# A change to a kernel

A Trainium2 kernel in raw Bass. Each change is traced through the code before it is run; then its result is given, and at the end why.

## The inputs

From the reference program:

~~~python
kernel_name = 'mk_decoder_preln_d1_seqx_r8_9a05ab'
~~~

The reference program's inputs, by name, type and shape:

~~~text
x: float32 [4, 256, 256]
ctx_512: float32 [4, 256, 64]
L0_attn_Wq: float32 [256, 1024]
L0_attn_Wk: float32 [256, 2048]
L0_attn_Wv: float32 [256, 2048]
L0_attn_Wb: float32 [256, 16]
L0_attn_Wa: float32 [256, 8]
L0_attn_A_log: float32 [8]
L0_attn_dt_bias: float32 [8]
L0_attn_conv_q_w: float32 [1024, 1, 4]
L0_attn_conv_k_w: float32 [2048, 1, 4]
L0_attn_conv_v_w: float32 [2048, 1, 4]
L0_attn_Wg: float32 [256, 1024]
L0_attn_norm_w: float32 [128]
L0_attn_Wo: float32 [1024, 256]
L0_xattn_Wq: float32 [64, 64]
L0_xattn_Wk: float32 [64, 64]
L0_xattn_gamma_raw: float32 []
L0_ffn_gate_w: float32 [8, 256]
L0_ffn_base_gate_up: float32 [256, 1408]
L0_ffn_base_down: float32 [704, 256]
L0_ffn_expert_gate_up: float32 [8, 256, 1408]
L0_ffn_expert_down: float32 [8, 704, 256]
~~~

## The kernel

This version passes the check below. Parts that the changes do not touch are left out, as marked.

~~~python
from contextlib import ExitStack
import numpy as np
import concourse.bass as bass
from concourse import mybir
F32 = mybir.dt.float32
ALU = mybir.AluOpType
ACT = mybir.ActivationFunctionType
P = 128
BATCH, SEQ, HID = 4, 256, 256
T = BATCH * SEQ
KT_H = HID // P
TT_N = T // P
HEADS, DH = 8, 128
STEPS = 64
# ... lines 15 to 21 stand in the diff
TOPK = int(SEQ * 0.3)
# ... lines 23 to 29 stand in the diff
def mask_table():
    j = np.arange(P)[:, None]
    i = np.arange(P)[None, :]
    out = {"ident": (i == j), "ones": np.ones((P, P)), "strict": (i > j)}
    t = np.arange(P)[:, None]
    out["cum"] = (t <= i // 2) & (t < STEPS)
    out["rest"] = (t > i // 2) & (t < STEPS)
    out["even"] = i == 2 * t
    out["odd"] = i == 2 * t + 1
# ... lines 39 to 50 stand in the diff
    c[:, 5] = -0.5
    c[:, 6] = 0.5
    c[:, 8:] = np.arange(8)
    out["scal"] = c
# ... lines 55 to 58 left out
MASK_AT = {}
# ... lines 60 to 64 left out
def some(v):
    return not isinstance(v, int) or v > 0
# ... lines 67 to 99 stand in the diff
    def mask(name, rows=P):
        at, n = MASK_AT[name]
        return masks[0:rows, at:at + n]
    ident, ones = mask("ident"), mask("ones")
# ... lines 104 to 112 left out
    rows = sb("rows", [STEPS, 2, HEADS])
# ... lines 114 to 116 left out
    scal = sb("scal", [P, HEADS, 4, BC])
# ... lines 118 to 124 left out
    kT = [sb(f"kT{i}", [P, BATCH, CH, MU]) for i in range(2)]
    qE = [sb(f"qE{i}", [P, BATCH, CH, STEPS]) for i in range(2)]
    vtok = [sb(f"vtok{i}", [P, BATCH, CH, DH]) for i in range(2)]
# ... lines 128 to 130 left out
    kraw = sb("kraw", [P, 2 * T])
    qraw = sb("qraw", [P, T])
    vraw = sb("vraw", [P, 2 * T])
# ... lines 134 to 139 stand in the diff
    osq = sb("osq", [P, T])
    sq = [osq[:, i * 512:(i + 1) * 512] for i in range(2)]
    gm = sb("gm", [STEPS, BC, STEPS])
    dx = sb("dx", [P, BC, STEPS])
# ... lines 144 to 162 stand in the diff
    simout = flat[2]
    simw = [sb(f"simw{i}", [P, SEQ]) for i in range(2)]
    m8 = sb("m8", [P, 8])
    thr = t["thr"]
# ... lines 167 to 184 left out
    ctx_used = sem("ctx_used")
    sim_out = sem("sim_out")
    sim_in0 = sem("sim_in0")
    sim_in1 = sem("sim_in1")
    topk_step = sem("topk_step")
# ... lines 190 to 201 left out
    proj_done = sem("proj_done")
# ... lines 203 to 205 left out
    silu_done = sem("silu_done")
# ... lines 207 to 214 left out
    beta_step = sem("beta_step")
    kn_done = sem("kn_done")
    osums_done = sem("osums_done")
    factor_done = sem("factor_done")
# ... lines 219 to 234 stand in the diff
    u_done = sem("u_done")
    o_mm = sem("o_mm")
# ... lines 237 to 241 left out
    kt_copied = sem("kt_copied")
    og_step = sem("og_step")
    wo_mm = sem("wo_mm")
# ... lines 245 to 248 left out
    wo_in = [wo_in0, wo_in1]
    raised = {"pe": [o_mm, oss_mm, u_mm, wo_mm], "dve": [acc_done, og_step], "act": [osq_done]}
# ... lines 251 to 258 stand in the diff
                if some(h):
                    pe.wait_ge(sums_done, 6 * h - 1 + i)
# ... lines 261 to 288 left out
    def b_free(pe, idx, h):
        if idx >= 4:
            kind, k = ITEMS[idx - 4]
            pe.wait_ge(left[kind], PER_HEAD[kind] * h + k + 1)
# ... lines 293 to 313 stand in the diff
        sp.dma_start(wqk[:, 0:CTX], dram["Wcq"]).then_inc(ctx_in, 16)
        sp.dma_start(wqk[:, CTX:2 * CTX], dram["Wck"]).then_inc(ctx_in, 16)
# ... lines 316 to 319 left out
        sp.dma_start(rows[:, 0, :], dram["A_log"].rearrange("(a n) -> a n", a=1).to_broadcast([STEPS, HEADS])).then_inc(small_in, 16)
        sp.dma_start(rows[:, 1, :], dram["dt_bias"].rearrange("(a n) -> a n", a=1).to_broadcast([STEPS, HEADS])).then_inc(small_in, 16)
# ... lines 322 to 325 left out
        for i in range(4):
            if some(8 + i):
                sp.wait_ge(ctx_used, 8 + i)
# ... lines 329 to 357 stand in the diff
        pe.wait_ge(ctx_in, 48)
        for i in range(11):
            bank = bankC[i % 2]
            if some(i - 1):
                pe.wait_ge(ctx_used, i - 1)
# ... lines 363 to 379 left out
    def context_copies(act):
        dst = [hT[:, 0:512], hT[:, 512:T], wqkT, qcT[:, 0:512], qcT[:, 512:T], kcT[:, 0:512], kcT[:, 512:T]] \
            + [simout[:, i * 512:(i + 1) * 512] for i in range(4)]
        for i, d in enumerate(dst):
            act.wait_ge(ctx_mm, i + 1)
            rows_, cols = d.shape[0], d.shape[1]
            nc.scalar.activation(d, bankC[i % 2][0:rows_, 0:cols], ACT.Copy).then_inc(ctx_used, 1)
    def tensor_program(pe):
        mm = nc.tensor.matmul
# ... lines 389 to 437 left out
        def norm(A, i):
            pe.wait_ge(sq_done, 6 * A.h + i + 1)
            a_free(pe, "norm", i, A.h)
            for c in range(4):
                last = mm(bankA[norm_bank(i)][:, c:c + 1], sq[i % 2][:, c * P:(c + 1) * P], ones[:, 0:1], start=True, stop=True)
# ... lines 443 to 491 stand in the diff
            h, par = C.h, C.par
            if ph == 0 and c > 0:
                for b in range(BATCH):
                    if some(12 * h + 4 * c):
# ... lines 496 to 498 left out
            if ph == 1:
                if c > 0:
                    if some(4 * h + c):
                        pe.wait_ge(o_done, 4 * h + c)
                elif not isinstance(h, int) or h > 0:
# ... lines 504 to 514 stand in the diff
                pe.wait_ge(u_done, 4 * h + c + 1)
                if c == 0:
# ... lines 517 to 533 left out
        def out_proj(C):
            pe.wait_ge(og_step, C.h + 2)
            pe.wait_ge(osums_done, C.h + 1)
            for n in range(4):
# ... lines 538 to 540 left out
                for k in range(2):
                    tile = 2 * n + k
                    last = mm(bankC[n % 2][:, k * HID:(k + 1) * HID], og[:, tile * P:(tile + 1) * P], wo[C.par][:, :],
                              start=True, stop=True)
# ... lines 545 to 575 stand in the diff
                    gates(B)
# ... lines 577 to 585 stand in the diff
        act.wait_ge(masks_in, 16)
        context_copies(act)
# ... lines 588 to 591 left out
        a(rstd[:, :], lnv[:, :], ACT.Exp, scale=-0.5).then_inc(rstd_done, 1)
# ... lines 593 to 610 left out
        def evac(A, p):
# ... lines 612 to 617 left out
            a(y[p % 2][:, :, :].rearrange("p b t -> p (b t)"), bankA[proj_bank(p)][:, :], ACT.Copy,
              scale=cwh[A.par][:, cb, 3:4]).then_inc(evac_done, 1)
        def silu(A, p):
# ... lines 621 to 631 left out
            dst = {0: kraw, 1: kraw, 2: qraw, 3: vraw, 4: vraw}[p // 2]
# ... lines 633 to 646 left out
        def decays(A, these):
            nc.scalar.preload_act_table_set(LN_EXP)
            for i in these:
# ... lines 650 to 656 left out
                dst = (dx if i < 2 else ex)[:, (i % 2) * 8:(i % 2 + 1) * 8, :]
# ... lines 658 to 666 left out
        def out_square(C, head):
            act.wait_ge(o_done, 4 * C.h + 4)
            act.wait_ge(oss_mm, C.h + 1)
            act.wait_ge(norm_mm, 6 * head + 6)
            a(osq[:, :], oT[:, :, :].rearrange("p b t -> p (b t)"), ACT.Square).then_inc(osq_done, 1)
        def keep_k(B):
            for b in range(BATCH):
                if b == 0:
                    act.wait_ge(silu_done, 10 * B.h + 10)
                if b == 0 and (not isinstance(B.h, int) or B.h >= 2):
                    act.wait_ge(ks_mm, 3 * (B.h - 1))
                    act.wait_ge(b_mm, B_ITEMS * (B.h - 1))
# ... lines 679 to 701 stand in the diff
                act.wait_ge(o_mm, 4 * C.h + c + 2)
                if c == 0:
                    act.wait_ge(og_step, C.h + 1)
                    act.wait_ge(osq_done, C.h + 1)
                a(oT[:, :, c * STEPS:(c + 1) * STEPS], bankC[1][:, 0:BATCH * STEPS].rearrange("p (b t) -> p b t", b=BATCH),
# ... lines 707 to 734 stand in the diff
                    silu(A, slot - 1)
                if B and slot == 10:
# ... lines 737 to 745 stand in the diff
        dve.wait_ge(x_in, 16)
        for n in range(TT_N):
# ... lines 748 to 752 left out
        for n in range(TT_N):
            v.tensor_scalar(xn[:, n, :], acc[:, n, :], mv[:, n, 0:1], rstd[:, n:n + 1], ALU.subtract, ALU.mult).then_inc(xn_done, 1)
# ... lines 755 to 775 left out
        def conv(A, p):
# ... lines 777 to 779 left out
            for k in range(1, CONV):
# ... lines 781 to 784 left out
                if k < 3:
                    if some(2 * ROUNDS * A.h + 2 * p + k - 1):
                        dve.wait_ge(topk_step, 2 * ROUNDS * A.h + 2 * p + k - 1)
                if k == 1 and p == 0:
                    dve.wait_ge(sim_in[A.par], 16 * (A.use + 1))
                v.scalar_tensor_tensor(out=y[p % 2][:, :, k:], in0=src[:, :, 0:SEQ - k], scalar=cwh[A.par][:, cb, 3 - k:4 - k],
                                       in1=y[p % 2][:, :, k:], op0=ALU.mult, op1=ALU.add).then_inc(conv_step, 1)
        def topk(A, k):
# ... lines 793 to 799 stand in the diff
                ins = v.match_replace(out=w, in_to_replace=m8[:, :], in_values=w, imm_value=-3.0e38)
            ins.then_inc(topk_step, 1)
        def norm_sum(A, i):
            dve.wait_ge(norm_mm, 6 * A.h + i + 1)
            bank = bankA[norm_bank(i)][:, 0:4]
            if i < 4:
                if i == 0 and some(A.h):
                    dve.wait_ge(kn_done, A.h)
                v.tensor_scalar(ksum[:, 4 * i:4 * i + 4], bank, 1e-24, None, ALU.max).then_inc(sums_done, 1)
            else:
                v.tensor_scalar(qn[:, :, (i - 4) * 4:(i - 3) * 4][:, A.h, :], bank, 1e-24, DH * EPS, ALU.max, ALU.mult).then_inc(sums_done, 1)
        def fold_beta(A):
            if some(A.h):
                dve.wait_ge(dm_done, 2 * A.h)
# ... lines 814 to 825 stand in the diff
            if kind == "gram":
                if b == 0:
                    dve.wait_ge(dm_done, 2 * B.h + 2)
                v.tensor_tensor(aT[:, b, :, :].rearrange("p c (t j) -> p (c t) j", j=2), bank.rearrange("p (t j) -> p t j", j=2),
                                dx[:, b * CH:(b + 1) * CH, :].rearrange("p c (n a) -> p (c n) a", a=1).to_broadcast([P, CH * STEPS, 2]),
                                ALU.mult).then_inc(at_done, 1)
            elif kind == "qk":
                if b == 0 and (not isinstance(B.h, int) or B.h >= 2):
                    if some(4 * (B.h - 1)):
                        dve.wait_ge(o_mm, 4 * (B.h - 1) + 1)
                v.tensor_tensor(mq[B.par][:, b, :, :].rearrange("p c n -> p (c n)"), bank[:, 0:CH * STEPS],
                                dm[:, b * CH:(b + 1) * CH, :].rearrange("p c n -> p (c n)"), ALU.mult).then_inc(qk_used, 1)
            elif kind == "kend":
                if b == 0:
                    dve.wait_ge(sh_done, B.h + 1)
                v.tensor_tensor(kend[:, b, :, :], bank.rearrange("p (c n) -> p c n", c=CH),
# ... lines 842 to 850 stand in the diff
            if ph == 0 and c > 0:
                if some(3 * h + c):
                    dve.wait_ge(ks_mm, 3 * h + c)
                for b in range(BATCH):
                    v.scalar_tensor_tensor(out=R[:, b, :], in0=bankC[0][:, b * P:(b + 1) * P],
                                           scalar=sh[par][:, 0, b * CH + c:b * CH + c + 1], in1=vtok[par][:, b, c, :],
                                           op0=ALU.mult, op1=ALU.add).then_inc(r_done, 1)
# ... lines 858 to 881 left out
        def out_add(E):
            dve.wait_ge(factor_done, E.h + 1)
            for n in range(4):
                dve.wait_ge(wo_mm, 4 * E.h + n + 2)
                for k in range(2):
                    tile = 2 * n + k
                    last = v.scalar_tensor_tensor(out=acc[:, tile, :], in0=bankC[n % 2][:, k * HID:(k + 1) * HID],
                                                  scalar=factor[:, tile:tile + 1], in1=acc[:, tile, :], op0=ALU.mult, op1=ALU.add)
                last.then_inc(acc_done, 1)
        def step(A, B, C, E):
# ... lines 892 to 914 stand in the diff
                    norm_sum(A, slot - 6)
# ... lines 916 to 929 stand in the diff
        g.tensor_scalar(scal[:, :, 0, :], scal[:, :, 0, :], -1.0, None, ALU.mult).then_inc(scal_done, 1)
# ... lines 931 to 948 left out
        def out_rms(E):
            pool.wait_ge(osums_done, E.h + 1)
            g.tensor_tensor(factor[:, :], factor[:, :], minus_half.to_broadcast([P, TT_N]), ALU.pow).then_inc(factor_done, 1)
        def decays(A):
            h = A.h
            pool.wait_ge(dexp_done, 4 * h + 2)
            if some(4 * h):
                pool.wait_ge(qk_used, 4 * h)
            g.tensor_tensor(dm[:, :, :], dx[:, :, :], mask("seen").rearrange("p (a n) -> p a n", a=1).to_broadcast([P, BC, STEPS]),
                            ALU.mult).then_inc(dm_done, 1)
# ... lines 959 to 966 stand in the diff
            if not isinstance(h, int) or h >= 2:
# ... lines 968 to 972 left out
            g.tensor_copy(sh[A.par][:, 3, :], beta_n[:, :]).then_inc(sh_done, 1)
        def q_decay(A):
            for i in range(2):
                pool.wait_ge(silu_done, 10 * A.h + 5 + i)
                if i == 0:
                    pool.wait_ge(dexp_done, 4 * A.h + 4)
                    if not isinstance(A.h, int) or A.h >= 2:
                        if some(4 * (A.h - 1)):
# ... lines 981 to 1001 stand in the diff
FT = -(-FF // P)
FT_ROWS = [min(P, FF - k * P) for k in range(FT)]
# ... lines 1004 to 1006 left out
def feed_forward(nc, t, dram):
    sb, sem, acc, thr = t["sb"], t["sem"], t["acc"], t["thr"]
# ... lines 1009 to 1012 left out
    at, _ = MASK_AT["ident"]
    ident = masks[:, at:at + P]
    at, _ = MASK_AT["scal"]
# ... lines 1016 to 1029 left out
    idx = sb("f_idx", [P, TT_N, 8], mybir.dt.uint32)
# ... lines 1031 to 1036 left out
    slot = sb("f_slot", [P, 2, TT_N], mybir.dt.uint32)
# ... lines 1038 to 1042 left out
    back = [sb(f"f_back{i}", [P, HID]) for i in range(4)]
# ... lines 1044 to 1046 left out
    aT = sb("f_actT", [P, 2, FT, P])
# ... lines 1048 to 1101 left out
    def sync_program(sp):
# ... lines 1103 to 1111 left out
        for e in range(WAYS):
# ... lines 1113 to 1124 left out
            full = FT - 1
# ... lines 1126 to 1135 left out
        for par in range(2):
# ... lines 1137 to 1151 left out
    def tensor_program(pe):
        mm = nc.tensor.matmul
# ... lines 1154 to 1190 left out
        def gate_up(job, xt, e, part):
            for c in (2 * part, 2 * part + 1):
                at = (c % 2) * FF + (c // 2) * FFH
# ... lines 1194 to 1198 left out
        def base(job, n):
# ... lines 1200 to 1206 left out
        def turn_job(job, par, e, products, turn=None):
# ... lines 1208 to 1210 left out
            for half in range(2):
# ... lines 1212 to 1218 left out
                for k in range(3 * half, 3 * half + 3):
                    rows = FT_ROWS[k]
# ... lines 1221 to 1233 left out
            for k in range(FT):
                rows = FT_ROWS[k]
# ... lines 1236 to 1264 left out
        a(am, simb, ACT.Sigmoid, scale=1.0 / 16).then_inc(f_sig, 1)
# ... lines 1266 to 1287 left out
        def copy_t(job, par, turn=None):
# ... lines 1289 to 1299 left out
        def turn_job(job, par, turn=None):
# ... lines 1301 to 1482 left out
        t["sem"] = lambda name: ctx.enter_context(nc.semaphore(name))
        t["banks"] = [ctx.enter_context(nc.psum_tensor(f"bank{i}", [P, 512], F32)) for i in range(8)]
        keep = lambda name, shape, dt=F32: ctx.enter_context(nc.sbuf_tensor(name, shape, dt))
# ... lines 1486 to 1488 left out
            t["sb"] = lambda name, shape, dt=F32: first.enter_context(nc.sbuf_tensor(name, shape, dt))
# ... lines 1490 to 1519 left out
def kernel(**inputs):
# ... lines 1521 to 1534 left out
    dram["masks"] = nc.dram_tensor("in_masks", table.shape, F32, kind="ExternalInput").ap()
# ... lines 1536 to 1542 left out
~~~

## The check

Each version is built for the chip and then run in the instruction-level simulator with its race detector on. The run must end, and the outputs must be finite and agree with the reference within bounds. A version can fail by a data race, a semaphore race, a deadlock, NaN or inf, wrong values, a read of memory that it has not written, or a refusal by the build. The simulator fills memory that was never written with NaN and refuses most reads of bytes that still belong to an earlier tile.

## Change 1, to the kernel above

~~~diff
--- before.py
+++ after.py
@@ -15,7 +15,9 @@
 CH = SEQ // STEPS
 MU = 2 * STEPS
 BC = BATCH * CH
-LEVELS = 6
+NB = 16
+BLOCKS = MU // NB
+SLAB = BLOCKS * (NB * MU + NB)
 CONV = 4
 EPS = 1e-5
 CTX = 64
@@ -23,7 +25,6 @@
 ROUNDS = -(-TOPK // 8)
 LN_EXP = "natural_log_exp_and_others"
 K_PROJ = 10
-B_ITEMS = 20 + 12 * (LEVELS - 1) + 8
 EXPERTS = 8
 JOBS = 2 * T // P + EXPERTS - 1
 SLOT_TILES = JOBS + JOBS % 2
@@ -39,12 +40,8 @@
     tt = np.arange(STEPS)[None, :]
     out["upto"] = t <= tt
     out["seen"] = t // 2 <= tt
-    out["neg0t"] = (i == j).astype(float) - ((j % 2 == 0) & (i == j + 1))
-    for lv in range(1, LEVELS + 1):
-        s = 2 ** lv
-        rows, cols = j, i
-        off = (rows // (2 * s) == cols // (2 * s)) & ((rows // s) % 2 == 1) & ((cols // s) % 2 == 0)
-        out[f"neg{lv}"] = (i == j).astype(float) - off
+    odd = np.arange(STEPS)[None, :] // NB
+    out["below"] = t // NB == 2 * odd + 1
     c = np.zeros((P, 16))
     c[:, 3] = EPS
     c[:, 4] = 1.0
@@ -67,33 +64,28 @@
 class Head:
     def __init__(self, h, par, use):
         self.h, self.par, self.use = h, par, use
-def run_heads(eng, step):
+def run_heads(step):
     head = lambda h: Head(h, h % 2, h // 2) if 0 <= h < HEADS else None
-    for s in range(4):
+    for s in range(HEADS + 3):
         step(head(s), head(s - 1), head(s - 2), head(s - 3))
-    with eng.Fori(0, HEADS // 2 - 2) as m:
-        step(Head(2 * m + 4, 0, m + 2), Head(2 * m + 3, 1, m + 1), Head(2 * m + 2, 0, m + 1), Head(2 * m + 1, 1, m))
-        step(Head(2 * m + 5, 1, m + 2), Head(2 * m + 4, 0, m + 2), Head(2 * m + 3, 1, m + 1), Head(2 * m + 2, 0, m + 1))
-    for s in range(HEADS, HEADS + 3):
-        step(None, head(s - 1), head(s - 2), head(s - 3))
 def b_items():
-    out = []
+    out = [("gram", b) for b in range(BATCH)]
     for b in range(BATCH):
-        out += [("gram", b), ("qk", b), ("vtok", b)]
-    out += [("x1", b) for b in range(BATCH)]
-    for lv in range(1, LEVELS + 1):
-        out += [("p", (lv - 1) * BATCH + b) for b in range(BATCH)]
-        out += [("xt", (lv - 1) * BATCH + b) for b in range(BATCH)]
-        if lv < LEVELS:
-            out += [("x", (lv - 1) * BATCH + b) for b in range(BATCH)]
-    out += [("kend", b) for b in range(BATCH)]
-    assert len(out) == B_ITEMS
+        out += [("qk", b), ("vtok", b)]
+    for kind in LEVEL_KINDS:
+        if kind == "t64":
+            out += [("kend", b) for b in range(BATCH)]
+        out += [(kind, u) for u in range(4 if kind == "x16" else 2)]
     return out
+LEVEL_KINDS = ("p16", "t16", "x16", "p32", "t32", "x32", "p64", "t64")
 ITEMS = b_items()
-QK_END = max(i for i, (kind, _) in enumerate(ITEMS) if kind == "qk") + 1
-V_END = max(i for i, (kind, _) in enumerate(ITEMS) if kind == "vtok") + 1
-PRE = 4 * BATCH
-PER_HEAD = {k: sum(1 for kind, _ in ITEMS if kind == k) for k in ("gram", "qk", "kend", "vtok", "x1", "p", "x", "xt")}
+B_ITEMS = len(ITEMS)
+AT = {item: i for i, item in enumerate(ITEMS)}
+QK_END = AT["qk", BATCH - 1] + 1
+V_END = AT["vtok", BATCH - 1] + 1
+PRE = 3 * BATCH
+PER_HEAD = {k: sum(1 for kind, _ in ITEMS if kind == k) for k in dict(ITEMS)}
+LEVEL_SLOT = {5: ("p16",), 6: ("t16",), 7: ("x16",), 8: ("p32",), 9: ("t32",), 10: ("x32",), 11: ("p64",)}
 def attention(nc, ctx, t, dram):
     sb, sem = t["sb"], t["sem"]
     masks = sb("masks", [P, MASK_W])
@@ -134,6 +126,7 @@
     ksum = sb("ksum", [P, BC])
     kn = sb("kn", [P, BC])
     beta_n = sb("beta_n", [P, BC])
+    minus_beta = sb("minus_beta", [P, BC])
     qn = sb("qn", [P, HEADS, TT_N])
     factor = sb("factor", [P, TT_N])
     kend = sb("kend", [P, BATCH, CH, DH])
@@ -144,19 +137,27 @@
     ex = sb("ex", [P, BC, STEPS])
     dm = sb("dm", [P, BC, STEPS])
     aT = sb("aT", [P, BATCH, CH, MU])
-    X = sb("X", [P, BATCH, CH, MU])
-    XT = sb("XT", [P, BATCH, CH, MU])
-    Pn = sb("Pn", [P, BATCH, CH, MU])
-    TT = sb("TT", [P, BATCH, CH, MU])
+    TT = [sb(f"TT{i}", [P, BATCH, CH, MU]) for i in range(2)]
+    x0 = sb("x0", [P, BC, STEPS])
+    xt0 = sb("xt0", [P, BC, STEPS])
+    P16 = sb("P16", [P, BC, MU])
+    X1 = sb("X1", [P, BC, STEPS])
+    P32 = sb("P32", [P, BC, NB * 2])
+    XP = X1
+    blk = sb("blk", [P, NB, NB])
+    inv = sb("inv", [P, 2, NB, NB])
+    term = sb("term", [P, 56])
+    a_rows = nc.dram_tensor("a_rows", (BC * SLAB,), F32, kind="Internal").ap()
+    inverses = nc.dram_tensor("inverses", (P, 2 * NB * NB), F32, kind="Internal").ap()
     R = sb("R", [P, BATCH, DH])
-    U = sb("U", [P, BATCH, DH])
+    U = R
     S = sb("S", [P, BATCH, DH])
     oT = sb("oT", [P, BATCH, SEQ])
     og = oT[:, :, :].rearrange("p b t -> p (b t)")
     bankA, bankB, bankC = t["banks"][0:2], t["banks"][2:6], t["banks"][6:8]
     zs = vraw[0:STEPS, 0:BC * 24].rearrange("p (n c) -> p n c", c=24)
     zt = vraw[0:STEPS, 512:512 + 768].rearrange("p (i n) -> p i n", i=3)
-    flat = [w[:, :, :, :].rearrange("p b c n -> p (b c n)") for w in (X, XT, Pn)]
+    flat = [w[:, :, :, :].rearrange("p b c n -> p (b c n)") for w in (aT, TT[0], TT[1])]
     hT, kcT = flat[0][0:CTX, 0:T], flat[0][0:CTX, T:2 * T]
     qcT, ctok = flat[1][0:CTX, 0:T], flat[1][:, T:T + 512]
     wqk, wqkT = flat[1][0:CTX, T + 512:T + 640], flat[1][0:CTX, T + 640:T + 768]
@@ -219,16 +220,27 @@
     qe_done = sem("qe_done")
     b_mm = sem("b_mm")
     at_done = sem("at_done")
-    diag0 = sem("diag0")
-    diag1 = sem("diag1")
-    gram_used = sem("gram_used")
     qk_used = sem("qk_used")
     kend_done = sem("kend_done")
     vtok_done = sem("vtok_done")
-    x1_used = sem("x1_used")
-    p_used = sem("p_used")
-    x_used = sem("x_used")
-    xt_used = sem("xt_used")
+    p16_done = sem("p16_done")
+    t16_done = sem("t16_done")
+    x16_done = sem("x16_done")
+    p32_done = sem("p32_done")
+    t32_done = sem("t32_done")
+    x32_done = sem("x32_done")
+    p64_done = sem("p64_done")
+    tt_done = sem("tt_done")
+    tt_zero = sem("tt_zero")
+    zeros_done = sem("zeros_done")
+    a_out = sem("a_out")
+    blk_in = sem("blk_in")
+    inv_step = sem("inv_step")
+    inv_done = sem("inv_done")
+    inv_out = sem("inv_out")
+    x0_in = sem("x0_in")
+    xt0_in = sem("xt0_in")
+    tt_in = sem("tt_in")
     ks_mm = sem("ks_mm")
     r_done = sem("r_done")
     u_mm = sem("u_mm")
@@ -251,8 +263,8 @@
     def raise_once(eng, who):
         for n in raised[who]:
             eng.sem_inc(n, 1)
-    left = {"gram": at_done, "qk": qk_used, "kend": kend_done, "vtok": vtok_done, "x1": x1_used,
-            "p": p_used, "x": x_used, "xt": xt_used}
+    left = {"gram": at_done, "qk": qk_used, "kend": kend_done, "vtok": vtok_done, "p16": p16_done, "t16": t16_done,
+            "x16": x16_done, "p32": p32_done, "t32": t32_done, "x32": x32_done, "p64": p64_done, "t64": tt_done}
     def a_free(pe, kind, i, h):
         if kind == "decay":
             if i < 2:
@@ -293,21 +305,6 @@
         elif not isinstance(h, int) or h > 0:
             kind, k = ITEMS[idx - 4 + B_ITEMS]
             pe.wait_ge(left[kind], PER_HEAD[kind] * (h - 1) + k + 1)
-    def diag(which, eng, B, b):
-        mine, k = (diag0, b) if b < BATCH // 2 else (diag1, b - BATCH // 2)
-        eng.wait_ge(at_done, 4 * B.h + b + 1)
-        which.tensor_tensor(aT[:, b, :, :], aT[:, b, :, :], mask("strict").rearrange("p (a n) -> p a n", a=1).to_broadcast([P, CH, MU]),
-                            ALU.mult).then_inc(mine, 1)
-        eng.wait_ge(mine, 6 * B.h + 3 * k + 1)
-        which.tensor_tensor(aT[:, b, :, :], aT[:, b, :, :], ident.rearrange("p (a n) -> p a n", a=1).to_broadcast([P, CH, MU]),
-                            ALU.add).then_inc(mine, 1)
-        eng.wait_ge(mine, 6 * B.h + 3 * k + 2)
-        if not isinstance(B.h, int) or B.h > 0:
-            eng.wait_ge(b_mm, B_ITEMS * B.h)
-        else:
-            eng.wait_ge(sim_out, 64)
-        which.tensor_tensor(XT[:, b, :, :], aT[:, b, :, :], mask("neg0t").rearrange("p (a n) -> p a n", a=1).to_broadcast([P, CH, MU]),
-                            ALU.mult).then_inc(mine, 1)
     def sync_program(sp):
         sp.dma_start(ctok.rearrange("p (n d) -> p n d", d=CTX),
                      dram["ctx"].rearrange("b s d -> (b s) d").rearrange("(n p) d -> p n d", p=P)).then_inc(ctx_in, 16)
@@ -329,29 +326,57 @@
             sp.dma_start(dram["sim"][2 * i:2 * i + 2].rearrange("n p m -> p n m"),
                          simout[:, i * 512:(i + 1) * 512].rearrange("p (n m) -> p n m", n=2)).then_inc(sim_out, 16)
         sp.wait_ge(sim_out, 64)
+        slabs = a_rows.rearrange("(n x) -> n x", x=SLAB)[:, 0:MU * MU].rearrange("n (r i) -> r n i", i=MU)
+        blocks = a_rows.rearrange("(p x) -> p x", x=SLAB // BLOCKS)[:, 0:NB * MU].rearrange("p (r i) -> p r i", i=MU)[:, :, 0:NB]
+        back = inverses.rearrange("(n q) (k r i) -> q k r n i", q=BLOCKS, k=2, i=NB)
+        def gather(B):
+            for b in range(BATCH):
+                sp.wait_ge(at_done, 4 * B.h + b + 1)
+                sp.dma_start(slabs[:, b * CH:(b + 1) * CH, :], aT[:, b, :, :]).then_inc(a_out, 16)
+            sp.wait_ge(a_out, 64 * (B.h + 1))
+            sp.dma_start(blk[:, :, :], blocks).then_inc(blk_in, 16)
+        def scatter(B):
+            sp.wait_ge(inv_done, B.h + 1)
+            sp.dma_start(inverses, inv[:, :, :, :].rearrange("p k r i -> p (k r i)")).then_inc(inv_out, 16)
+            sp.wait_ge(inv_out, 16 * (B.h + 1))
+            if B.h == 0:
+                sp.wait_ge(zeros_done, 1)
+            else:
+                sp.wait_ge(b_mm, B_ITEMS * (B.h - 1) + AT["p16", 1] + 1)
+                sp.wait_ge(t16_done, 2 * B.h)
+            sp.wait_ge(tt_zero, B.h + 1)
+            for q in range(0, BLOCKS, 2):
+                rows_, at = slice(q * NB, (q + 1) * NB), q // 2 * NB
+                sp.dma_start(x0[rows_, :, at:at + NB], back[q, 1]).then_inc(x0_in, 16)
+            for q in range(1, BLOCKS, 2):
+                rows_, at = slice(q * NB, (q + 1) * NB), q // 2 * NB
+                sp.dma_start(xt0[rows_, :, at:at + NB], back[q, 0]).then_inc(xt0_in, 16)
+            for q in range(0, BLOCKS, 2):
+                rows_ = slice(q * NB, (q + 1) * NB)
+                sp.dma_start(TT[B.par][rows_, :, :, rows_].rearrange("p b c n -> p (b c) n"), back[q, 0]).then_inc(tt_in, 16)
         def step(A, B, C, E):
+            if B:
+                gather(B)
             if A:
-                if not isinstance(A.h, int) or A.h >= 2:
-                    if some(2 * ROUNDS * (A.h - 1)):
-                        sp.wait_ge(topk_step, 2 * ROUNDS * (A.h - 1))
+                if A.h >= 2:
+                    sp.wait_ge(topk_step, 2 * ROUNDS * (A.h - 1))
                 sp.dma_start(simw[A.par][:, :], dram["sim"][A.h]).then_inc(sim_in[A.par], 16)
-                if not isinstance(A.h, int) or A.h >= 2:
-                    if some(K_PROJ * (A.h - 1)):
-                        sp.wait_ge(proj_done, K_PROJ * (A.h - 1))
+                if A.h >= 2:
+                    sp.wait_ge(proj_done, K_PROJ * (A.h - 1))
                 for i, (w, j) in enumerate((("Wq", 0), ("Wk", 0), ("Wk", 1), ("Wv", 0), ("Wv", 1))):
                     src = dram[w].rearrange("(k p) (j h n) -> p k j h n", p=P, n=DH, h=HEADS)[:, :, j, A.h, :]
                     sp.dma_start(wbuf[A.par][:, :, i, :], src).then_inc(w_in[A.par], 16)
             if B:
-                if not isinstance(B.h, int) or B.h >= 2:
-                    if some(4 * (B.h - 1)):
-                        sp.wait_ge(wo_mm, 4 * (B.h - 1) + 1)
+                scatter(B)
+                if B.h >= 2:
+                    sp.wait_ge(wo_mm, 4 * (B.h - 1) + 1)
                 sp.dma_start(wg[B.par][:, :, :], dram["Wg"].rearrange("(k p) (h n) -> h p k n", p=P, n=DH)[B.h]).then_inc(wo_in[B.par], 16)
                 sp.dma_start(wo[B.par][:, :], dram["Wo"].rearrange("(h p) n -> h p n", p=P)[B.h]).then_inc(wo_in[B.par], 16)
-            if B and isinstance(B.h, int) and B.h == 0:
+            if B and B.h == 0:
                 sp.wait_ge(zero_done, 1)
                 for m in range(SLOT_TILES):
                     sp.dma_start(dram["slots_x"][m], zero).then_inc(slots_zeroed, 16)
-        run_heads(sp, step)
+        run_heads(step)
     PROJ = [1, 2, 0, 3, 4]
     def context_products(pe):
         mm = nc.tensor.matmul
@@ -443,49 +468,70 @@
             last.then_inc(norm_mm, 1)
         def b_item(idx, B):
             kind, n = ITEMS[idx]
-            b, lv = n % BATCH, n // BATCH + 1
             h, par, bank = B.h, B.par, bankB[idx % 4]
             b_free(pe, idx, h)
-            if kind == "gram" and b == 0:
-                pe.wait_ge(silu_done, 10 * h + 10)
-            if kind == "kend" and b == 0:
-                pe.wait_ge(kt_copied, 4 * h + 4)
-            if kind == "vtok" and b == 0:
-                pe.wait_ge(silu_done, 10 * h + 10)
-            if kind == "x1":
-                pe.wait_ge(diag0 if b < 2 else diag1, 6 * h + 3 * (b % 2) + 3)
-            if kind == "p":
-                if lv == 1:
-                    pe.wait_ge(diag0 if b < 2 else diag1, 6 * h + 3 * (b % 2) + 3)
-                    pe.wait_ge(x1_used, 4 * h + b + 1)
+            if kind in ("gram", "qk", "vtok", "kend"):
+                b = n
+                if kind != "kend" and b == 0:
+                    pe.wait_ge(silu_done, 10 * h + 10)
+                if kind == "kend" and b == 0:
+                    pe.wait_ge(kt_copied, 4 * h + 4)
+                for c in range(CH):
+                    out = bank[:, c * P:(c + 1) * P]
+                    kc = kraw[:, (b * CH + c) * MU:(b * CH + c + 1) * MU]
+                    if kind == "gram":
+                        last = mm(out, kc, kc, start=True, stop=True)
+                    elif kind == "qk":
+                        at = (b * CH + c) * STEPS
+                        last = mm(bank[:, c * STEPS:(c + 1) * STEPS], kc, qraw[:, at:at + STEPS], start=True, stop=True)
+                    elif kind == "kend":
+                        last = nc.tensor.transpose(out, kT[par][:, b, c, :], ident)
+                    else:
+                        at = (b * CH + c) * MU
+                        last = nc.tensor.transpose(out, vraw[:, at:at + MU], ident)
+                last.then_inc(b_mm, 1)
+                return
+            if kind == "p16":
+                pe.wait_ge(at_done, 4 * h + 2 * n + 2)
+                pe.wait_ge(x0_in, 64 * (h + 1))
+            elif kind == "t16":
+                pe.wait_ge(p16_done, 2 * h + n + 1)
+                pe.wait_ge(xt0_in, 64 * (h + 1))
+            elif kind == "x16":
+                pe.wait_ge(t16_done, 2 * h + n // 2 + 1)
+                pe.wait_ge(tt_in, 64 * (h + 1))
+                for c in range(CH):
+                    last = nc.tensor.transpose(bank[:, c * P:(c + 1) * P], TT[par][:, n, c, :], ident)
+                last.then_inc(b_mm, 1)
+                return
+            elif kind == "p32":
+                pe.wait_ge(x16_done, 4 * h + 2 * n + 2)
+            elif kind == "t32":
+                pe.wait_ge(p32_done, 2 * h + n + 1)
+            elif kind == "x32":
+                pe.wait_ge(t32_done, 2 * h + n + 1)
+            elif kind == "p64":
+                pe.wait_ge(x32_done, 2 * h + n + 1)
+            else:
+                pe.wait_ge(p64_done, 2 * h + n + 1)
+            for k in range(BC // 2):
+                m = n * (BC // 2) + k
+                a_m, t_m = aT[:, m // CH, m % CH, :], TT[par][:, m // CH, m % CH, :]
+                cols = slice(k * STEPS, (k + 1) * STEPS)
+                if kind == "p16":
+                    last = mm(bank[:, cols], a_m, x0[:, m, :], start=True, stop=True)
+                elif kind == "t16":
+                    last = mm(bank[:, cols], P16[:, m, :], xt0[:, m, :], start=True, stop=True)
+                elif kind == "p32":
+                    last = mm(bank[:, cols], a_m, X1[:, m, :], start=True, stop=True)
+                elif kind == "t32":
+                    last = mm(bank[0:32, cols], P32[:, m, :], t_m.rearrange("p (g s c) -> p g s c", s=2, c=32)[:, :, 1, :], start=True, stop=True)
+                elif kind == "x32":
+                    last = nc.tensor.transpose(bank[0:64, cols], t_m[0:64, 0:64], ident[0:64, 0:64])
+                elif kind == "p64":
+                    last = mm(bank[64:128, cols], a_m[0:64, 64:128], XP[0:64, m, :], start=True, stop=True)
                 else:
-                    pe.wait_ge(x_used, 20 * h + (lv - 2) * BATCH + b + 1)
-            if kind == "x":
-                pe.wait_ge(xt_used, 24 * h + n + 1)
-            if kind == "xt":
-                pe.wait_ge(p_used, 24 * h + n + 1)
-                if lv > 1:
-                    if some(24 * h + n - BATCH + 1):
-                        pe.wait_ge(xt_used, 24 * h + n - BATCH + 1)
-            for c in range(CH):
-                out = bank[:, c * P:(c + 1) * P]
-                kc = kraw[:, (b * CH + c) * MU:(b * CH + c + 1) * MU]
-                if kind == "gram":
-                    last = mm(out, kc, kc, start=True, stop=True)
-                elif kind == "qk":
-                    at = (b * CH + c) * STEPS
-                    last = mm(bank[:, c * STEPS:(c + 1) * STEPS], kc, qraw[:, at:at + STEPS], start=True, stop=True)
-                elif kind == "kend":
-                    last = nc.tensor.transpose(out, kT[par][:, b, c, :], ident)
-                elif kind == "vtok":
-                    at = (b * CH + c) * MU
-                    last = nc.tensor.transpose(out, vraw[:, at:at + MU], ident)
-                elif kind in ("x1", "x"):
-                    last = nc.tensor.transpose(out, XT[:, b, c, :], ident)
-                elif kind == "p":
-                    last = mm(out, aT[:, b, c, :], X[:, b, c, :], start=True, stop=True)
-                else:
-                    last = mm(out, Pn[:, b, c, :], XT[:, b, c, :], start=True, stop=True)
+                    last = mm(bank[0:64, cols], XP[64:128, m, :], t_m[64:128, 64:128], start=True, stop=True)
             last.then_inc(b_mm, 1)
         def scan(C, slot):
             c, ph = slot // 3, slot % 3
@@ -504,11 +550,11 @@
                     if some(4 * h):
                         pe.wait_ge(acc_done, 4 * h + 1)
                 if c == 0:
-                    pe.wait_ge(xt_used, 24 * h + 24)
+                    pe.wait_ge(tt_done, 2 * h + 2)
                 for b in range(BATCH):
                     if c > 0:
                         pe.wait_ge(r_done, 12 * h + 4 * (c - 1) + b + 1)
-                    last = mm(bankC[1][:, b * P:(b + 1) * P], TT[:, b, c, :], R[:, b, :] if c else vtok[par][:, b, c, :],
+                    last = mm(bankC[1][:, b * P:(b + 1) * P], TT[par][:, b, c, :], R[:, b, :] if c else vtok[par][:, b, c, :],
                               start=True, stop=True)
                 last.then_inc(u_mm, 1)
             if ph == 2:
@@ -545,31 +591,23 @@
                 last.then_inc(wo_mm, 1)
         def step(A, B, C, E):
             if B:
-                for idx in range(PRE - BATCH):
+                for idx in range(PRE):
                     b_item(idx, B)
             if E:
                 out_sums(E)
             if A:
                 decays(A, (0, 1))
-            if B:
-                for idx in range(PRE - BATCH, PRE):
-                    b_item(idx, B)
             if E:
                 out_proj(E)
-            at = PRE
             for slot in range(12):
                 if B:
-                    for idx in range(at, at + BATCH):
-                        b_item(idx, B)
-                    at += BATCH
+                    for kind in LEVEL_SLOT.get(slot, ()):
+                        for u in range(PER_HEAD[kind]):
+                            b_item(AT[kind, u], B)
                 if A and slot == 0:
                     decays(A, (2, 3))
                 if C:
                     scan(C, slot)
-                if B and slot % 2 and slot < 11:
-                    for idx in range(at, at + BATCH):
-                        b_item(idx, B)
-                    at += BATCH
                 if A and slot < 10:
                     proj(A, slot)
                 if B and slot == 10:
@@ -577,9 +615,9 @@
                 if A and slot >= 6:
                     norm(A, slot - 6)
             if B:
-                for idx in range(at, B_ITEMS):
+                for idx in range(AT["kend", 0], B_ITEMS):
                     b_item(idx, B)
-        run_heads(pe, step)
+        run_heads(step)
     def scalar_program(act):
         a = nc.scalar.activation
         raise_once(act, "act")
@@ -679,23 +717,40 @@
                 a(kT[B.par][:, b, :, :].rearrange("p c n -> p (c n)"), kraw[:, b * 512:(b + 1) * 512], ACT.Copy).then_inc(kt_copied, 1)
         def copy_b(idx, B):
             kind, n = ITEMS[idx]
-            b, lv = n % BATCH, n // BATCH + 1
-            if kind not in ("vtok", "x1", "x", "xt"):
+            if kind not in ("vtok", "x16", "p32", "t32", "x32", "p64", "t64"):
                 return
             act.wait_ge(b_mm, B_ITEMS * B.h + idx + 1)
-            if kind == "x1" and b == 0:
-                act.wait_ge(sim_out, 64)
+            bank = bankB[idx % 4]
             if kind == "vtok":
+                b = n
                 if b == 0:
                     act.wait_ge(kn_done, B.h + 1)
-                    if not isinstance(B.h, int) or B.h >= 2:
+                    if B.h >= 2:
                         act.wait_ge(u_mm, 4 * (B.h - 1) + 1)
                 for c in range(CH):
-                    last = a(vtok[B.par][:, b, c, :], bankB[idx % 4][:, c * P:(c + 1) * P], ACT.Copy, scale=kn[:, b * CH + c:b * CH + c + 1])
+                    last = a(vtok[B.par][:, b, c, :], bank[:, c * P:(c + 1) * P], ACT.Copy, scale=kn[:, b * CH + c:b * CH + c + 1])
                 last.then_inc(vtok_done, 1)
                 return
-            dst = {"x1": X, "x": X, "xt": TT if lv == LEVELS else XT}[kind]
-            a(dst[:, b, :, :].rearrange("p c n -> p (c n)"), bankB[idx % 4][:, :], ACT.Copy).then_inc(left[kind], 1)
+            ms = slice(n * (BC // 2), (n + 1) * (BC // 2))
+            full = bank[:, :].rearrange("p (m c) -> p m c", c=STEPS)
+            tt = TT[B.par][:, :, :, :].rearrange("p b c n -> p (b c) n")
+            if kind == "x16":
+                a(X1[:, n * CH:(n + 1) * CH, :].rearrange("p m (g c) -> p m g c", c=32),
+                  bank[:, :].rearrange("p (m g s c) -> p m g s c", g=2, s=2, c=32)[:, :, :, 0, :], ACT.Copy).then_inc(x16_done, 1)
+            elif kind == "p32":
+                if B.h == 0:
+                    act.wait_ge(zeros_done, 1)
+                a(P32[32:64, ms, :], full[32:64, :, 0:32], ACT.Copy)
+                a(P32[96:128, ms, :], full[96:128, :, 32:64], ACT.Copy).then_inc(p32_done, 1)
+            elif kind == "t32":
+                a(tt[0:32, ms, 32:64], full[0:32, :, 0:32], ACT.Copy)
+                a(tt[64:96, ms, 96:128], full[0:32, :, 32:64], ACT.Copy).then_inc(t32_done, 1)
+            elif kind == "x32":
+                a(XP[0:64, ms, :], full[0:64, :, :], ACT.Copy).then_inc(x32_done, 1)
+            elif kind == "p64":
+                a(XP[64:128, ms, :], full[64:128, :, :], ACT.Copy).then_inc(p64_done, 1)
+            else:
+                a(tt[0:64, ms, 64:128], full[0:64, :, :], ACT.Copy).then_inc(tt_done, 1)
         def scan(C, slot):
             c, ph = slot // 3, slot % 3
             if ph == 2:
@@ -707,28 +762,21 @@
                   ACT.Copy).then_inc(o_done, 1)
         def step(A, B, C, E):
             if B:
-                for idx in range(PRE - BATCH):
+                for idx in range(PRE):
                     copy_b(idx, B)
             if A:
                 decays(A, (0, 1))
             if B:
                 keep_k(B)
-                for idx in range(PRE - BATCH, PRE):
-                    copy_b(idx, B)
-            at = PRE
             for slot in range(12):
                 if B:
-                    for idx in range(at, at + BATCH):
-                        copy_b(idx, B)
-                    at += BATCH
+                    for kind in LEVEL_SLOT.get(slot, ()):
+                        for u in range(PER_HEAD[kind]):
+                            copy_b(AT[kind, u], B)
                 if A and slot == 0:
                     decays(A, (2, 3))
                 if C:
                     scan(C, slot)
-                if B and slot % 2 and slot < 11:
-                    for idx in range(at, at + BATCH):
-                        copy_b(idx, B)
-                    at += BATCH
                 if A and slot < 10:
                     evac(A, slot)
                 if A and 1 <= slot <= 10:
@@ -737,9 +785,12 @@
                     gates(B)
                 if A and 5 <= slot <= 10:
                     square(A, slot - 5)
+            if B:
+                for u in range(2):
+                    copy_b(AT["t64", u], B)
             if C:
                 out_square(C, A.h if A else HEADS - 1)
-        run_heads(act, step)
+        run_heads(step)
     def vector_program(dve):
         v = nc.vector
         raise_once(dve, "dve")
@@ -793,7 +844,7 @@
             w = simw[A.par][:, :]
             if k == 2 * ROUNDS - 1:
                 at = (TOPK - 1) % 8
-                ins = v.tensor_copy(thr[:, A.h:A.h + 1] if isinstance(A.h, int) else thr[:, bass.ds(A.h, 1)], m8[:, at:at + 1])
+                ins = v.tensor_copy(thr[:, A.h:A.h + 1], m8[:, at:at + 1])
             elif k % 2 == 0:
                 ins = v.max(out=m8[:, :], in_=w)
             else:
@@ -814,12 +865,15 @@
                 dve.wait_ge(sh_done, A.h)
             dve.wait_ge(sums_done, 6 * A.h + 4)
             v.reciprocal(beta_n[:, :], ksum[:, :]).then_inc(beta_step, 1)
-            dve.wait_ge(beta_step, 2 * A.h + 1)
+            dve.wait_ge(beta_step, 3 * A.h + 1)
+            v.scalar_tensor_tensor(out=minus_beta[:, :], in0=beta_n[:, :], scalar=-1.0, in1=scal[:, :, 3, :][:, A.h, :], op0=ALU.mult,
+                                   op1=ALU.mult).then_inc(beta_step, 1)
+            dve.wait_ge(beta_step, 3 * A.h + 2)
             v.tensor_tensor(beta_n[:, :], beta_n[:, :], scal[:, :, 3, :][:, A.h, :], ALU.mult).then_inc(beta_step, 1)
         def evac_b(idx, B):
             kind, n = ITEMS[idx]
-            b, lv = n % BATCH, n // BATCH + 1
-            if kind not in ("gram", "qk", "kend", "p"):
+            b = n
+            if kind not in ("gram", "qk", "kend", "p16", "t16"):
                 return
             dve.wait_ge(b_mm, B_ITEMS * B.h + idx + 1)
             bank = bankB[idx % 4][:, :]
@@ -842,9 +896,18 @@
                                 sh[B.par][:, 1, b * CH:(b + 1) * CH].rearrange("p (c a) -> p c a", a=1).to_broadcast([P, CH, DH]),
                                 ALU.mult).then_inc(kend_done, 1)
             else:
-                v.tensor_tensor(Pn[:, b, :, :], bank.rearrange("p (c n) -> p c n", c=CH),
-                                mask(f"neg{lv}").rearrange("p (a n) -> p a n", a=1).to_broadcast([P, CH, MU]),
-                                ALU.mult).then_inc(p_used, 1)
+                ms = slice(n * (BC // 2), (n + 1) * (BC // 2))
+                quads = lambda w, s: w[:, ms, :].rearrange("p m (g s c) -> p m g s c", s=2, c=NB)[:, :, :, s, :]
+                got = bank.rearrange("p (m g c) -> p m g c", g=BLOCKS // 2, c=NB)
+                if kind == "p16":
+                    if B.h == 0:
+                        dve.wait_ge(zeros_done, 1)
+                    keep = mask("below").rearrange("p (a g c) -> p a g c", a=1, c=NB).to_broadcast([P, BC // 2, BLOCKS // 2, NB])
+                    v.tensor_tensor(quads(P16, 0), got, keep, ALU.mult).then_inc(p16_done, 1)
+                else:
+                    dve.wait_ge(tt_zero, B.h + 1)
+                    tt = TT[B.par][:, :, :, :].rearrange("p b c n -> p (b c) n")
+                    v.tensor_tensor(quads(tt, 1), got, xt0[:, ms, :].rearrange("p m (g c) -> p m g c", c=NB), ALU.add).then_inc(t16_done, 1)
         def scan(C, slot):
             c, ph = slot // 3, slot % 3
             h, par = C.h, C.par
@@ -892,23 +955,16 @@
             if B:
                 for idx in range(PRE):
                     evac_b(idx, B)
-                for b in range(BATCH // 2):
-                    diag(nc.vector, dve, B, b)
             if E:
                 out_rms(E)
                 out_add(E)
-            at = PRE
             for slot in range(12):
                 if B:
-                    for idx in range(at, at + BATCH):
-                        evac_b(idx, B)
-                    at += BATCH
+                    for kind in LEVEL_SLOT.get(slot, ()):
+                        for u in range(PER_HEAD[kind]):
+                            evac_b(AT[kind, u], B)
                 if C:
                     scan(C, slot)
-                if B and slot % 2 and slot < 11:
-                    for idx in range(at, at + BATCH):
-                        evac_b(idx, B)
-                    at += BATCH
                 if A and slot < 10:
                     conv(A, slot)
                 if A and slot >= 6:
@@ -916,14 +972,18 @@
                 if A and slot == 9:
                     fold_beta(A)
             if B:
-                for idx in range(at, B_ITEMS):
-                    evac_b(idx, B)
+                for b in range(BATCH):
+                    evac_b(AT["kend", b], B)
             if C:
                 out_gate(C)
-        run_heads(dve, step)
+        run_heads(step)
     def gpsimd_program(pool):
         g = nc.gpsimd
         g.memset(zero, 0.0).then_inc(zero_done, 1)
+        g.memset(x0[:, :, :], 0.0)
+        g.memset(xt0[:, :, :], 0.0)
+        g.memset(P32[:, :, :], 0.0)
+        g.memset(P16[:, :, :], 0.0).then_inc(zeros_done, 1)
         pool.wait_ge(masks_in, 16)
         pool.wait_ge(small_in, 160)
         pool.wait_ge(scal_done, 4)
@@ -959,8 +1019,8 @@
         def fold_beta(A):
             h = A.h
             pool.wait_ge(dm_done, 2 * h + 1)
-            pool.wait_ge(beta_step, 2 * h + 2)
-            g.tensor_tensor(dx[:, :, :], dx[:, :, :], beta_n[:, :].rearrange("p (n a) -> p n a", a=1).to_broadcast([P, BC, STEPS]),
+            pool.wait_ge(beta_step, 3 * h + 3)
+            g.tensor_tensor(dx[:, :, :], dx[:, :, :], minus_beta[:, :].rearrange("p (n a) -> p n a", a=1).to_broadcast([P, BC, STEPS]),
                             ALU.mult).then_inc(dm_done, 1)
         def scalars(A):
             h = A.h
@@ -981,21 +1041,50 @@
                             pool.wait_ge(o_mm, 4 * (A.h - 1) + 1)
                 g.tensor_tensor(qE[A.par][:, 2 * i:2 * i + 2, :, :].rearrange("p b c t -> p (b c t)"), qraw[:, i * 512:(i + 1) * 512],
                                 ex[:, i * 8:(i + 1) * 8, :].rearrange("p n t -> p (n t)"), ALU.mult).then_inc(qe_done, 1)
+        def clear(B):
+            if B.h == 0:
+                pool.wait_ge(ctx_used, 11)
+            elif B.h == 1:
+                pool.wait_ge(sim_out, 64)
+            else:
+                pool.wait_ge(u_mm, 4 * (B.h - 1) + 1)
+            g.memset(TT[B.par][:, :, :, :].rearrange("p b c n -> p (b c n)"), 0.0).then_inc(tt_zero, 1)
+        def invert(B):
+            w, wt, n = inv[:, 0, :, :], inv[:, 1, :, :], 2 * NB - 2
+            pool.wait_ge(blk_in, 16 * (B.h + 1))
+            if B.h:
+                pool.wait_ge(inv_out, 16 * B.h)
+            g.affine_select(out=w, in_=blk[:, :, :], pattern=[[-1, NB], [1, NB]], compare_op=ALU.is_gt, fill=0.0, base=0,
+                            channel_multiplier=0).then_inc(inv_step, 1)
+            pool.wait_ge(inv_step, n * B.h + 1)
+            g.affine_select(out=w, in_=w, pattern=[[-1, NB], [1, NB]], compare_op=ALU.not_equal, fill=1.0, base=0,
+                            channel_multiplier=0).then_inc(inv_step, 1)
+            for j in range(1, NB - 1):
+                k = NB - 1 - j
+                step_term = term[:, 0:j * k].rearrange("p (r i) -> p r i", i=k)
+                pool.wait_ge(inv_step, n * B.h + 2 * j)
+                g.tensor_tensor(step_term, w[:, 0:j, j:j + 1].to_broadcast([P, j, k]), blk[:, j:j + 1, j + 1:].to_broadcast([P, j, k]),
+                                ALU.mult).then_inc(inv_step, 1)
+                pool.wait_ge(inv_step, n * B.h + 2 * j + 1)
+                g.tensor_tensor(w[:, 0:j, j + 1:], w[:, 0:j, j + 1:], step_term, ALU.add).then_inc(inv_step, 1)
+            pool.wait_ge(inv_step, n * B.h + n)
+            g.tensor_copy(wt, w.rearrange("p r i -> p i r")).then_inc(inv_done, 1)
         def step(A, B, C, E):
+            if B:
+                clear(B)
             if A:
                 start(A)
-            if B:
-                for b in range(BATCH // 2, BATCH):
-                    diag(nc.gpsimd, pool, B, b)
             if E:
                 out_rms(E)
+            if B:
+                invert(B)
             if A:
                 decays(A)
                 norm(A)
                 fold_beta(A)
                 scalars(A)
                 q_decay(A)
-        run_heads(pool, step)
+        run_heads(step)
     return {"sync": sync_program, "pe": tensor_program, "act": scalar_program, "dve": vector_program, "pool": gpsimd_program}
 FF = 704
 FFH = FF // 2
~~~

### Trace

1. The diff, hunk by hunk.
- Constants: `NB = 16`, `BLOCKS = 8`, `SLAB = 8*(2048+16) = 16512`; the `neg` masks give way to `below`.
- `run_heads` unrolls 11 steps; `b_items` is rebuilt.
- New SBUF: `minus_beta`, `TT[0..1]`, `x0`, `xt0`, `P16`, `X1` (also `XP`), `P32`, `blk`, `inv`, `term`; DRAM `a_rows`, `inverses`; `U = R`; `flat` now aliases `aT`, `TT[0]`, `TT[1]`.
- New semaphores; `diag` removed with its waits on `b_mm` and `sim_out`.
- Sync: `gather`, `scatter`.
- PE, ACT, DVE: new level items, `LEVEL_SLOT`; `fold_beta` has three increments.
- Pool: four memsets, `clear`, `invert`.

2. Items. gram 0-3, qk/vtok 4-11, p16 12-13, t16 14-15, x16 16-19, p32 20-21, t32 22-23, x32 24-25, p64 26-27, kend 28-31, t64 32-33; `B_ITEMS = 34`. With idx%4, head h+1's gram 0 uses `bankB[0]`. `b_free` waits on `ITEMS[0-4+34] = ITEMS[30]`, which is kend 2 (30%4 = 2, `bankB[2]`). The last user of `bankB[0]` in head h is item 32, t64 0, and of `bankB[1]` item 33. Is the ACT copy of t64 out of `bankB[0]` ordered before the next gram matmul writes there?

3. Run it for h = 1, step s = 2. PE begins the step with `b_item(0, B)`: `b_free` gives `pe.wait_ge(kend_done, 4*0+2+1)`, then `pe.wait_ge(silu_done, 20)`. ACT in step 1 raises `silu_done` to 20 with `silu(A, 9)` at slot 10, and only after the slot loop runs `copy_b(AT["t64", u], B)`, reading `full[0:64]` of `bankB[0]` and `bankB[1]`. So `silu_done >= 20` precedes the t64 copy in ACT's stream and orders nothing after it. `kend_done >= 3` is a DVE count, and says nothing of ACT's t64 copy. Other PE waits between t64 matmuls and gram 0: item 33's `b_free` waits kend 1 (`kend_done >= 2`) and `p64_done`; neither follows the t64 copy, which itself waits `b_mm >= 33`, the t64 0 matmul. Nothing PE waits on before gram 0 of head 1 is issued after `tt_done` rises. Gram 0 writes `bank[:, c*P:(c+1)*P]` on all 128 partitions of `bankB[0]` while ACT may still read partitions 0-63. That is an unordered write against a read of the same PSUM bytes; the Trainium skill, "PSUM — Partial Sum Buffer", states that two engines on one bank and quadrant collide.

4. Gram 1 (`bankB[1]`) waits `ITEMS[31]`, kend 3, not t64 1: the same gap. Gram 2 (`bankB[2]`) waits `ITEMS[32]`, `tt_done >= 1`; the real last user is kend 2, covered by gram 0's wait. Gram 3 waits `tt_done >= 2`; kend 3 covered by gram 1's wait. The old count was 20+60+8 = 88, a multiple of 4, which kept the wrap aligned; 34 is not. The fault stands from head 1 on, on every head.

5. An earlier hazard: `aT` is now `flat[0]`, holding `hT` and `kcT`. DVE's first gram evacuation writes `aT` after `b_mm >= 1`; PE ran the context products before that, and its last products waited on `ctx_used`, so ACT's writes of `hT`, `kcT` and PE's reads precede it through `b_mm`, matmuls completing in program order. Closed.

6. `clear(B)`: h=0 waits `ctx_used >= 11`, after all context products read `qcT`, `ctok`, `wqk` in `TT[0]`. h=1 waits `sim_out >= 64` for `simout = TT[1]`. h=2 waits `u_mm >= 5`, the four scans of head 0 plus the initial raise. Each reader is covered.

7. `aT` rewrite for head h+1 against the gather DMA of head h. DVE writes after gram matmuls, which follow p16 of head h, which waited `x0_in`, behind `inv_done`, `blk_in`, `a_out`. Ordered transitively. PE's p32/p64 reads of `aT` precede the gram in PE order. `a_rows` rewrite for h+1 against the `blocks` read: sync waited `inv_done >= h+1`, after `blk_in`. `blk` rewrite follows the same wait.

8. Layout of `blocks`. Slab n, row r, column i sits at n*16512 + 128r + i. Partition p = 8n+q starts at p*2064 = n*16512 + q*2048 + 16q, that is row 16q, column 16q. Largest offset: q=7, r=15, i=15: 14448+1920+15 = 16383 < 16384, all written. The view `[:, 0:2048]` stays within 2064. Bounds hold.

9. `invert`. n = 30: 2 selects plus 14×2 = 30 increments. j=1 waits n*h+2, then +3; j=14 waits 28, 29; final wait 30. `term` need: max j(15-j) = 56. h≥1's first select waits `inv_out >= 16h`. Counts agree. The `blk` lower part is finite and masked by the first select; the update reads only `j+1:` columns.

10. `scatter` shared semaphores: `x0_in`, `xt0_in`, `tt_in` each take four DMAs, waited at 64(h+1). `a_out` at 64(h+1). Only full counts are waited for. x0 reuse: `b_mm >= 34(h-1)+14` is p16 1; `xt0` is read by t16 matmuls and DVE, covered by `t16_done >= 2h`. The `inverses` rewrite follows `inv_done`, whose chain passes gram of the next head, after PE's `tt_in` wait at x16. This closes.

11. `zeros_done` is raised only by the fourth memset. Whether it orders the first three Pool memsets in the detector is not settled; each Q7 core keeps its own partitions in FIFO order, so on the chip they precede. Left as a minor possibility.

12. TT: the `tt_in` DMAs write even diagonal blocks (columns s=0), DVE t16 writes s=1 columns; these two write disjoint bytes. DVE waits `tt_zero`. x32 overwrites `XP[0:64]` after t32, which follows both p32 matmuls that read `X1`. p64 copy n writes `XP[64:128, ms]`, while p64 matmuls read `XP[0:64]`: disjoint partitions.

13. Operand legality. t32 copy moves partitions 0-31 to 64-95 on ACT: quadrant starts. `p64` output starts at partition 64 with 64-row operands at 0; `t64` operands at 64, output at 0. The x16 copy and `quads` have three free dims. Nothing printed shows a refusal; the Trainium skill does not say whether `affine_select` accepts these compare ops. SBUF: removed 4×8 KiB; added 16+4+4+8+4+2+1+2 = 41 KiB and about 0.3, less `U` 2 KiB: growth about 7 KiB, total not formable from the printed lines.

14. `U = R`: the lines writing `U` are left out, so that alias is not judged.

15. Deadlock check, step 1. Sync gathers first, needing `at_done`, needing `dm_done >= 2` from Pool's step 0. Pool's `invert` needs `blk_in`, then proceeds to `decays(A)`. PE p16 at slot 5 waits `x0_in`; sync's scatter comes after weight loads for A, whose waits refer to older heads. ACT's `decays` does not need Pool's invert. Step 2: Pool `clear` h=1 waits `sim_out`. For B.h=2 in step 3, `u_mm >= 5` is from step 2. No cycle appears.

16. Weighing. Steps 2-4 give an unordered PE write to `bankB[0]` and `bankB[1]` against ACT's t64 reads, present in the program whatever the timing, first met at head 1's gram. A build refusal or the `zeros_done` question would come earlier but is only possible. The forecast is a data race in PSUM.

Verdict before the run: it fails with a data race (chance of passing: 6 in 100).

### Result

The version failed with a data race.

~~~text
PsumBankConflict: PSUM bank conflict (core 0): Activation READ(bank2) and the earlier PE WRITE(bank2) both use PSUM bank 2, partitions 0-31, and nothing orders them: the earlier instruction is PE instruction #370 and engine Activation is only synchronized with PE instructions through #359.
Prior Instruction I-1069 :  PE Matmult out=[dt.float32@bank2_set+256:[[512, 128], [1, 128]]] in=[dt.float32@kraw_set+256:[[2048, 128], [1, 128]], dt.float32@kraw_set+256:[[2048, 128], [1, 128]]] start_tensor_calc=True stop_tensor_calc=True tile_size=(128, 128) tile_position=(0, 0) 
Current Instruction I-5448 : ACT Activation wait:S[b_mm]>=33 out=[dt.float32@TT0_set+64:[[2048, 64], [128, 8], [1, 64]]] in=[dt.float32@bank2_set:[[512, 64], [1, 512]], 0, 1, 0] func=ActivationFunctionType.Copy  update:S[tt_done]++1
~~~

## Trying a fix

Steps 2 and 3 found this. PE #370 writes bank2, or `bankB[0]`, at +256: head 1's gram 0. Activation's `b_mm>=33` copy still reads head 0's t64 0. `b_free` must name each bank's last item: 32, 33, 30, 31, which also mends step 4's gram 1.

~~~diff
--- before.py
+++ after.py
@@ -304,5 +304,5 @@
             pe.wait_ge(left[kind], PER_HEAD[kind] * h + k + 1)
         elif not isinstance(h, int) or h > 0:
-            kind, k = ITEMS[idx - 4 + B_ITEMS]
+            kind, k = ITEMS[idx + (B_ITEMS - 1 - idx) // 4 * 4]
             pe.wait_ge(left[kind], PER_HEAD[kind] * (h - 1) + k + 1)
     def sync_program(sp):
~~~

Gram 0 and 1 now wait `tt_done` 2(h-1)+1 and +2; gram 2 and 3 wait kend 2 and 3. No cycle arises, as the t64 copies themselves wait only for PE work already issued in the preceding step, and no wait ahead of them on ACT needs PE's next step. No count or space changes. Head 0 ran through its first t64 copy, so most new layouts are exercised. Later heads' buffer reuse, the `U = R` alias and final values remain unproved, which is the main risk. Chance of passing: 77 in 100.

The patched version passed the check.

The run confirms the wait on each bank's last item and bears on later heads, `U = R` and the values. It was not run on a chip. The patch cures the fault: gram 0 and 1 give up their overlap with the t64 copies. A `tt_done` wait for `2 * h` before gram 0 would also do. "Head 0 ran through its first t64 copy" is false: the failing run stopped at it. No run tested gram 1 alone.

## Why change 1 failed

`b_free` waits for the evacuation of the item four places back. That frees the right bank only if banks rotate unbroken across heads, a rule that comes from the code. `bankB[idx % 4]` restarts at each head. The passing kernel was protected by `B_ITEMS` = 88, a multiple of 4; the new count leaves 2.

A chip would be exposed too (not run): the Trainium skill, "PSUM — Partial Sum Buffer", states that two engines on one bank and quadrant at once raise an error and readers mostly get wrong data.

The trace in hindsight. Steps 2 and 3 decided it and named the reported pair. Step 4's second gap, gram 1 against t64 1 on `bankB[1]`, follows from the same arithmetic; the patched version waits there for `tt_done`, but no run isolated it.

Step 13, "growth about 7 KiB", omits the masks: seven of 512 B go and `below` adds 256 B, leaving about 4 KiB if `MASK_W` (left out) follows the table.

Steps 5, 6 and 15 rested partly on left-out lines: the context products and ACT's `decays`. The patched version keeps the memsets, `affine_select` and `U = R`, which settles steps 11, 13 and 14 for the build and simulator only.

To carry over. When a change alters the number of items per head in a ring of PSUM banks indexed `idx % 4` and freed by a wait on the item four back, check that the count is still a multiple of the ring size. If not, compare each bank's real last reader at the head boundary with the item that is waited for.
